# A change to a kernel

A Trainium2 kernel in Tile for eight cores. Each change is traced through the code before it is run; then its result is given, and at the end why.

## The inputs

From the reference program:

~~~python
kernel_name = 'mk_adj_resnorm_d1_adj_r2_eda5fe'
~~~

The reference program's inputs, by name, type and shape, before any split over the cores:

~~~text
x: bfloat16 [64, 128, 512]
adj: bfloat16 [64, 128, 128]
L0_gnn_n2e_q_w: bfloat16 [512, 512]
L0_gnn_n2e_q_b: bfloat16 [512]
L0_gnn_n2e_k_w: bfloat16 [512, 512]
L0_gnn_n2e_k_b: bfloat16 [512]
L0_gnn_n2e_v_w: bfloat16 [512, 512]
L0_gnn_n2e_v_b: bfloat16 [512]
L0_gnn_e2n_q_w: bfloat16 [512, 512]
L0_gnn_e2n_q_b: bfloat16 [512]
L0_gnn_e2n_k_w: bfloat16 [512, 512]
L0_gnn_e2n_k_b: bfloat16 [512]
L0_gnn_e2n_v_w: bfloat16 [512, 512]
L0_gnn_e2n_v_b: bfloat16 [512]
L0_gnn_norm1_g: bfloat16 [512]
L0_gnn_norm1_b: bfloat16 [512]
L0_gnn_norm2_g: bfloat16 [512]
L0_gnn_norm2_b: bfloat16 [512]
L0_gnn_norm3_g: bfloat16 [512]
L0_gnn_norm3_b: bfloat16 [512]
L0_gnn_ffn_w1: bfloat16 [2048, 512]
L0_gnn_ffn_b1: bfloat16 [2048]
L0_gnn_ffn_w2: bfloat16 [512, 2048]
L0_gnn_ffn_b2: bfloat16 [512]
~~~

## The kernel

This version passes the check below.

~~~python
from concourse import mybir
import concourse.bass as bass
import concourse.replica_groups as rg
from concourse.libnrt import PhysicalAddress
from concourse.masks import make_identity
BF = mybir.dt.bfloat16
F32 = mybir.dt.float32
ACT = mybir.ActivationFunctionType
OP = mybir.AluOpType
AX = mybir.AxisListType
ADD_MIN = None
NG = 8
P = 128
D = 512
H = 8
EPS = 1e-5
NEG = -1e30
T0 = 4
def input_shard_spec():
    ax = ("core_a", "core_b", "hbm")
    pre = "L0_gnn_"
    spec = {"x": (ax, None, None), "adj": (ax, None, None)}
    for nme in ("e2n_q_w", "e2n_k_w", "e2n_v_w"):
        spec[pre + nme] = (ax[:2], ax[2])
    spec[pre + "ffn_w1"] = (ax, None)
    spec[pre + "ffn_w2"] = (None, ax)
    spec[pre + "ffn_b1"] = (ax,)
    return spec
def kernel(tc, ins, outs):
    nc = tc.nc
    out = outs[0][:]
    W = {k[len("L0_gnn_"):]: v[:] for k, v in ins.items() if k.startswith("L0_gnn_")}
    x, adj = ins["x"][:], ins["adj"][:]
    import contextlib
    es = contextlib.ExitStack()
    with es:
        const = es.enter_context(tc.sbuf_pool(name="const", bufs=1))
        wp = es.enter_context(tc.sbuf_pool(name="wp", bufs=1))
        stg = es.enter_context(tc.sbuf_pool(name="stg", bufs=1))
        act = es.enter_context(tc.sbuf_pool(name="act", bufs=2))
        att = es.enter_context(tc.sbuf_pool(name="att", bufs=2))
        sml = es.enter_context(tc.sbuf_pool(name="sml", bufs=4))
        ps_s = es.enter_context(tc.psum_pool(name="ps_s", bufs=4))
        ps_t = es.enter_context(tc.psum_pool(name="ps_t", bufs=2))
        ps_m = es.enter_context(tc.psum_pool(name="ps_m", bufs=2))
        dram = es.enter_context(tc.tile_pool(name="dram", bufs=1, space=bass.MemoryType.DRAM))
        idb = const.tile([P, P], BF, name="idb")
        make_identity(nc, idb[:])
        warm = const.tile([P, 1], F32, name="warm")
        nc.vector.memset(warm[:], 0.0)
        wz = const.tile([P, D], BF, name="wz")
        nc.vector.memset(wz[:], 0.0)
        epst = const.tile([P, 1], F32, name="epst")
        nc.vector.memset(epst[:], EPS)
        mhalf = const.tile([P, 1], F32, name="mhalf")
        nc.gpsimd.memset(mhalf[:], -0.5)
        xn = const.tile([P, NG, D], BF, name="xn")
        xr = x.rearrange("g p f -> p g f")
        stage = act.tile([P, 16, D], BF, name="stage", tag="hT", bufs=1)
        def wsrc(name):
            return W[name].rearrange("(c p) i -> p c i", p=P)
        rowsA = ["n2e_q_b", "n2e_k_b"]
        rowsB = ["e2n_q_b", "e2n_k_b", "norm1_g", "norm1_b", "norm2_g", "norm2_b", "ffn_b1"]
        NA, NR = 8, 4 * 6 + 2 + 8
        NB = NR - NA
        vrowA = const.tile([NA, P], BF, name="vrowA")
        vrowB = att.tile([P, 4, P], BF, name="vrowB", tag="bb", bufs=1)[0:NB, 0, :]
        col = {}
        def load_rows(names, t, r0, base, eng):
            for nme in names:
                n = W[nme].shape[0] // P
                eng.dma_start(out=t[r0 - base:r0 - base + n, :], in_=W[nme].rearrange("(c p) -> c p", p=P))
                col[nme] = r0
                r0 += n
        bc = {}
        def load_bc(nme, eng):
            t = const.tile([P, D], BF, name="bc_" + nme)
            eng.dma_start(out=t[:], in_=W[nme].unsqueeze(0).to_broadcast([P, D]))
            bc[nme] = t
        xT = [const.tile([P, 4, D], BF, name=f"xT{h}") for h in range(2)]
        wT = {}
        for nme in ["n2e_q_w", "n2e_k_w", "n2e_v_w"]:
            wT[nme] = wp.tile([P, 4, D], BF, name="T_" + nme)
        WE, WF = 768, 2052
        mineE = wp.tile([P, WE], BF, name="mineE")
        mineF = wp.tile([P, WF], BF, name="mineF")
        allE = wp.tile([P, 8, WE], BF, name="allE")
        allF = wp.tile([P, 8, WF], BF, name="allF")
        raw = stage[:, 0:2, :].rearrange("p a (b f) -> p (a b) f", f=256)
        def load_T(dst, src):
            nc.sync.dma_start_transpose(out=dst, in_=src)
        xrows = x.rearrange("g p f -> (g p) f")
        load_rows(rowsA, vrowA, 0, 0, nc.scalar)
        load_T(xT[0][:, :, 0:256], xrows[0:256, :])
        load_T(wT["n2e_q_w"][:], W["n2e_q_w"])
        load_T(wT["n2e_k_w"][:], W["n2e_k_w"])
        adn = const.tile([P, NG, P], BF, name="adn")
        nc.scalar.dma_start(out=adn[:], in_=adj.rearrange("g p f -> p g f"))
        load_bc("n2e_v_b", nc.scalar)
        load_T(wT["n2e_v_w"][:], W["n2e_v_w"])
        load_T(xT[0][:, :, 256:512], xrows[256:512, :])
        sE = stg.tile([P, 3, 256], BF, name="sE")
        for k, nme in enumerate(("e2n_k_w", "e2n_v_w", "e2n_q_w")):
            nc.scalar.dma_start(out=sE[:, k, :], in_=W[nme])
        load_T(raw, W["ffn_w1"])
        load_T(mineF[:, 1024:2048].rearrange("p (c o) -> p c o", c=2), W["ffn_w2"])
        load_rows(rowsB, vrowB, NA, NA, nc.sync)
        nc.sync.dma_start(out=xn[:, 4:8, :], in_=xr[:, 4:8, :])
        nc.sync.dma_start(out=xn[:, 0:4, :], in_=xr[:, 0:4, :])
        for nme in ["e2n_v_b", "norm2_g", "norm2_b", "ffn_b2", "norm3_g", "norm3_b"]:
            load_bc(nme, nc.sync)
        PE, DVE, SCA, POOL, SP = (mybir.EngineType.PE, mybir.EngineType.DVE, mybir.EngineType.Activation, mybir.EngineType.Pool,
                                  mybir.EngineType.SP)
        evi = [0]
        def evac(dst, src):
            evi[0] += 1
            if evi[0] % 3 == 0:
                nc.scalar.activation(dst, src, ACT.Copy)
            else:
                nc.vector.tensor_copy(dst, src)
        vcol = const.tile([P, NR], F32, name="vcol")
        vcolb = const.tile([P, NR], BF, name="vcolb")
        def do_vcol(vrow, r0, n):
            pt = ps_t.tile([P, 8, P], BF, name="tp", tag="tp")
            nc.tensor.transpose(pt[:, 0, 0:n], vrow, idb[0:n, 0:n])
            nc.vector.tensor_copy(vcol[:, r0:r0 + n], pt[:, 0, 0:n])
            nc.vector.tensor_copy(vcolb[:, r0:r0 + n], pt[:, 0, 0:n])
        def vc(nme, c):
            k = col[nme] + c
            return vcol[:, k:k + 1]
        def w1_lhs(ic, f):
            return allF[:, f // 2, ic * 256 + (f % 2) * P:ic * 256 + (f % 2) * P + P]
        def w2_rhs(f):
            return allF[:, f // 2, 1024 + (f % 2) * D:1024 + (f % 2) * D + D]
        def k2_lhs(ic, oc):
            return allE[:, 2 * oc + ic // 2, (ic % 2) * 384:(ic % 2) * 384 + P]
        def v2_rhs(ic):
            return allE[:, ic // 2::2, (ic % 2) * 384 + P:(ic % 2) * 384 + 256]
        def q2_lhs(ic, oc):
            return allE[:, 2 * oc + ic // 2, (ic % 2) * 384 + 256:(ic % 2) * 384 + 384]
        def n2e_lhs(nme):
            return lambda ic, oc: wT[nme][:, ic, oc * P:(oc + 1) * P]
        mB = const.tile([P, NG, P], BF, name="mB")
        mBT = const.tile([P, NG, P], BF, name="mBT")
        r3 = const.tile([P, NG, D], BF, name="r3")
        b1r = const.tile([P, 8, 4], BF, name="b1r")
        b1c = const.tile([P, 16], F32, name="b1c")
        k2b = const.tile([P, 4], F32, name="k2b")
        v2b = const.tile([P, D], F32, name="v2b")
        cb2 = const.tile([P, D], BF, name="cb2")
        qT = [act.tile([P, 4, D], BF, name="qT", tag="qT") for h in range(2)]
        kT = [act.tile([P, 4, D], BF, name="kT", tag="kT") for h in range(2)]
        q2T = [act.tile([P, 4, D], BF, name="q2T", tag="q2T") for h in range(2)]
        k2T = [act.tile([P, 4, D], BF, name="k2T", tag="k2T") for h in range(2)]
        n1T = [act.tile([P, 4, D], BF, name="n1T", tag="n1T") for h in range(2)]
        n2T = [act.tile([P, 4, D], BF, name="n2T", tag="n2T") for h in range(2)]
        def xT_units(h):
            def one(g):
                pt = ps_t.tile([P, 4, 2, P], BF, name="tp", tag="tp")
                for k in range(2):
                    for c in range(4):
                        nc.tensor.transpose(pt[:, c, k, :], xn[:, h * 4 + g + k, c * P:(c + 1) * P], idb[:])
                evac(xT[h][:, :, g * P:(g + 2) * P], pt[:].rearrange("p c k f -> p c (k f)"))
            return [lambda g=g: one(g) for g in (0, 2)]
        def do_masks():
            nc.vector.tensor_scalar(out=mB[:], in0=adn[:], scalar1=0.0, scalar2=NEG, op0=OP.is_le, op1=OP.mult)
            pt = ps_t.tile([P, NG, P], BF, name="tp", tag="tp")
            for g in range(NG):
                nc.tensor.transpose(pt[:, g, :], mB[:, g, :], idb[:])
            nc.vector.tensor_copy(mBT[:], pt[:])
        def proj_units(dst, wt, src, bias, pr):
            ts = slice(pr * 256, pr * 256 + 256)
            def one(o2):
                pm = ps_m.tile([P, 2, 256], F32, name="mm", tag="mm")
                for k in range(2):
                    for ic in range(4):
                        nc.tensor.matmul(pm[:, k, :], lhsT=wt(ic, o2 * 2 + k), rhs=src[:, ic, ts],
                                         start=(ic == 0), stop=(ic == 3))
                for k in range(2):
                    nc.scalar.activation(dst[:, o2 * 2 + k, ts], pm[:, k, :], ACT.Identity, bias=bias(o2 * 2 + k))
            return [lambda o2=o2: one(o2) for o2 in range(2)]
        def e2n_bias():
            b0 = col["norm1_b"]
            bb = att.tile([P, 4, P], BF, name="bb", tag="bb", bufs=1)
            nc.gpsimd.tensor_copy(out=bb[:], in_=vcolb[:, b0:b0 + 4].unsqueeze(2).to_broadcast([P, 4, P]))
            pm = ps_m.tile([P, D], F32, name="mm", tag="mm")
            for oc in range(4):
                for ic in range(4):
                    nc.tensor.matmul(pm[:, oc:oc + 1], lhsT=k2_lhs(ic, oc), rhs=vcolb[:, b0 + ic:b0 + ic + 1],
                                     start=(ic == 0), stop=(ic == 3))
            kb = col["e2n_k_b"]
            nc.vector.tensor_tensor(out=k2b[:], in0=pm[:, 0:4], in1=vcol[:, kb:kb + 4], op=OP.add)
            pm = ps_m.tile([P, D], F32, name="mm", tag="mm")
            for ic in range(4):
                nc.tensor.matmul(pm[:], lhsT=bb[:, ic, :], rhs=v2_rhs(ic), start=(ic == 0), stop=(ic == 3))
            nc.vector.tensor_tensor(out=v2b[:], in0=pm[:], in1=bc["e2n_v_b"][:], op=OP.add)
        def e2n_gain(ic):
            kv = allE[:, ic // 2::2, (ic % 2) * 384:(ic % 2) * 384 + 256]
            nc.vector.tensor_scalar(out=kv, in0=kv, scalar1=vc("norm1_g", ic), scalar2=None, op0=OP.mult)
        def prep_E():
            pt = ps_t.tile([P, 8, P], BF, name="tp", tag="tp")
            for j in range(2):
                for k in range(3):
                    nc.tensor.transpose(pt[:, 3 * j + k, :], sE[:, k, j * P:(j + 1) * P], idb[:])
            nc.vector.tensor_copy(mineE[:], pt[:, 0:6, :].rearrange("p a b -> p (a b)"))
        def prep_F():
            b0, kb = col["norm2_b"], col["ffn_b1"]
            pm = ps_m.tile([P, D], F32, name="mm", tag="mm")
            for c in range(2):
                for ic in range(4):
                    nc.tensor.matmul(pm[:, c:c + 1], lhsT=raw[:, ic, c * P:(c + 1) * P],
                                     rhs=vcolb[:, b0 + ic:b0 + ic + 1], start=(ic == 0), stop=(ic == 3))
            b1 = sml.tile([P, 2], F32, name="b1", tag="b1")
            nc.vector.tensor_tensor(out=b1[:], in0=pm[:, 0:2], in1=vcol[:, kb:kb + 2], op=OP.add)
            nc.vector.tensor_copy(mineF[:, 2048:2050], b1[:])
            nc.vector.tensor_tensor(out=mineF[:, 2050:2052], in0=b1[:], in1=mineF[:, 2048:2050], op=OP.subtract)
            for ic in range(4):
                nc.vector.tensor_scalar(out=mineF[:, ic * 256:(ic + 1) * 256], in0=raw[:, ic, :],
                                        scalar1=vc("norm2_g", ic), scalar2=None, op0=OP.mult)
        class Att:
            def __init__(self, kind, g):
                self.kind, self.g = kind, g
                self.normed = False
                self.hf, self.gi = divmod(g, 4)
                self.ts = slice(self.gi * P, (self.gi + 1) * P)
                if kind == 1:
                    self.q, self.k, self.mask, self.wv, self.src = qT[self.hf], kT[self.hf], mBT, (lambda ic: wT["n2e_v_w"][:, ic, :]), xT[self.hf]
                else:
                    self.q, self.k, self.mask, self.wv, self.src = q2T[self.hf], k2T[self.hf], mB, v2_rhs, n1T[self.hf]
            def scores(self):
                self.sc = [ps_s.tile([P, 4, P], F32, name="sc", tag="sc") for _ in range(2)]
                self.nmx = sml.tile([P, H], F32, name="nmx", tag="nmx")
                self.sm = sml.tile([P, H], F32, name="sm", tag="sm")
                for a in range(2):
                    r = slice(64 * a, 64 * a + 64)
                    for c in range(4):
                        nc.tensor.matmul(self.sc[a][:, c, :], lhsT=self.q[r, c, self.ts], rhs=self.k[r, c, self.ts],
                                         start=True, stop=True)
            def maskmax(self, half):
                for c in (2 * half, 2 * half + 1):
                    for a in range(2):
                        h = 2 * c + a
                        nc.vector.tensor_tensor_reduce(out=self.sc[a][:, c, :], in0=self.sc[a][:, c, :],
                                                       in1=self.mask[:, self.g, :], scale=-0.125, scalar=3e38,
                                                       op0=OP.add, op1=OP.min, accum_out=self.nmx[:, h:h + 1])
            def vproj(self, pool, tag):
                self.v = att.tile([P, D], BF, name="v", tag="v", bufs=3)
                pm = pool.tile([P, D], F32, name="pv", tag=tag)
                for ic in range(4):
                    nc.tensor.matmul(pm[:], lhsT=self.src[:, ic, self.ts], rhs=self.wv(ic),
                                     start=(ic == 0), stop=(ic == 3))
                vb = bc["n2e_v_b"] if self.kind == 1 else v2b
                nc.vector.tensor_tensor(out=self.v[:], in0=pm[:], in1=vb[:], op=OP.add)
            def exp(self, a):
                if a == 0:
                    self.w = att.tile([P, 2, 4, P], BF, name="w", tag="w")
                for c in range(4):
                    h = 2 * c + a
                    nc.scalar.activation(self.w[:, a, c, :], self.sc[a][:, c, :], ACT.Exp, bias=self.nmx[:, h:h + 1],
                                         scale=-1.0, accum_out=self.sm[:, h:h + 1])
            def wtrans_dma(self, a):
                if a == 0:
                    self.wt = att.tile([P, 2, 4, P], BF, name="wt", tag="wt")
                nc.sync.dma_start_transpose(out=self.wt[:, a], in_=self.w[:, a].rearrange("p c f -> p (c f)"))
            def wtrans(self):
                self.pt = ps_t.tile([P, 2, 4, P], BF, name="tp", tag="tp")
                for a in range(2):
                    for c in range(4):
                        nc.tensor.transpose(self.pt[:, a, c, :], self.w[:, a, c, :], idb[:])
                self.wt = att.tile([P, 2, 4, P], BF, name="wt", tag="wt")
                nc.vector.tensor_copy(self.wt[:], self.pt[:])
            def recip(self):
                self.rs = sml.tile([P, H], F32, name="rs", tag="rs")
                nc.vector.reciprocal(self.rs[:], self.sm[:])
            def av(self, pool, tag):
                self.pav = pool.tile([P, H, 64], F32, name="av", tag=tag)
                for h in range(H):
                    nc.tensor.matmul(self.pav[:, h, :], lhsT=self.wt[:, h % 2, h // 2, :],
                                     rhs=self.v[:, h * 64:(h + 1) * 64], start=True, stop=True)
            def zmul(self):
                self.z = att.tile([P, D], F32, name="z", tag="z")
                nc.vector.tensor_tensor(out=self.z[:].rearrange("p (h d) -> p h d", h=H), in0=self.pav[:],
                                        in1=self.rs[:].unsqueeze(2).to_broadcast([P, H, 64]), op=OP.mult)
            def resid(self):
                nc.gpsimd.tensor_tensor(out=self.z[:], in0=self.z[:], in1=xn[:, self.g, :], op=OP.add)
            def bn(self):
                if self.normed:
                    return
                self.normed = True
                self.mv = sml.tile([P, 2], F32, name="mv", tag="mv")
                self.rstd = sml.tile([P, 1], F32, name="rstd", tag="rstd")
                ln_stats(self.z[:], self.mv, self.rstd)
            def apply(self):
                self.n = att.tile([P, D], BF, name="n1", tag="n1")
                nc.vector.tensor_scalar(out=self.n[:], in0=self.z[:], scalar1=self.mv[:, 0:1], scalar2=self.rstd[:],
                                        op0=OP.subtract, op1=OP.mult)
            def to_T(self, dma):
                dst = (n1T if self.kind == 1 else n2T)[self.hf][:, :, self.ts]
                if dma:
                    nc.sync.dma_start_transpose(out=dst, in_=self.n[:])
                    return
                pt = ps_t.tile([P, 4, P], BF, name="tp", tag="tp")
                for c in range(4):
                    nc.tensor.transpose(pt[:, c, :], self.n[:, c * P:(c + 1) * P], idb[:])
                nc.vector.tensor_copy(dst, pt[:])
            def mk_r3(self):
                if self.kind == 2:
                    g = self.g
                    nc.gpsimd.tensor_tensor(out=r3[:, g, :], in0=self.n[:], in1=bc["norm2_g"][:], op=OP.mult)
                    nc.gpsimd.tensor_tensor(out=r3[:, g, :], in0=r3[:, g, :], in1=cb2[:], op=OP.add)
        def ln_stats_act(z, mv, rstd):
            st = sml.tile([P, 6], F32, name="st", tag="st")
            nc.vector.bn_stats(st[:], z)
            nc.vector.bn_aggr(mv[:], st[:])
            sd = sml.tile([P, 1], F32, name="sd", tag="sd")
            nc.scalar.activation(sd[:], mv[:, 1:2], ACT.Sqrt, bias=epst[:])
            return sd
        def ln_stats(z, mv, rstd):
            st = sml.tile([P, 6], F32, name="st", tag="st")
            nc.vector.bn_stats(st[:], z)
            nc.vector.bn_aggr(mv[:], st[:])
            nc.gpsimd.tensor_scalar(out=rstd[:], in0=mv[:, 1:2], scalar1=EPS, scalar2=None, op0=OP.add)
            nc.gpsimd.tensor_tensor(out=rstd[:], in0=rstd[:], in1=mhalf[:], op=OP.pow)
        def ln(z, dst):
            mv = sml.tile([P, 2], F32, name="mv", tag="mv")
            rstd = sml.tile([P, 1], F32, name="rstd", tag="rstd")
            ln_stats(z, mv, rstd)
            nc.vector.tensor_scalar(out=dst, in0=z, scalar1=mv[:, 0:1], scalar2=rstd[:], op0=OP.subtract, op1=OP.mult)
        def run(units):
            for u in units:
                u()
        fq = []
        def fill(n):
            for _ in range(n):
                if fq:
                    fq.pop(0)()
        order = [(1, g) for g in range(NG)] + [(2, g) for g in range(NG)]
        jobs = [Att(k, g) for k, g in order]
        def J(i):
            return jobs[i] if 0 <= i < len(jobs) else None
        hTs = [None, None]
        def ffn1_units(hf):
            hTs[hf] = act.tile([P, 16, D], BF, name="hT", tag="hT", bufs=1)
            def one(f, pr):
                ts = slice(pr * 256, pr * 256 + 256)
                pm = ps_m.tile([P, 256], F32, name="mm", tag="mm")
                for ic in range(4):
                    nc.tensor.matmul(pm[:], lhsT=w1_lhs(ic, f), rhs=n2T[hf][:, ic, ts],
                                     start=(ic == 0), stop=(ic == 3))
                nc.scalar.activation(hTs[hf][:, f, ts], pm[:], ACT.Gelu, bias=b1c[:, f:f + 1])
            return [lambda f=f, pr=pr: one(f, pr) for pr in range(2) for f in range(16)]
        zf = [None] * NG
        def ffn2_units(g, pool, tag, ident):
            hf, gi = divmod(g, 4)
            st = {}
            def piece(q):
                if q == 0:
                    st["pm"] = pool.tile([P, D], F32, name="y", tag=tag)
                    if ident:
                        nc.tensor.matmul(st["pm"][:], lhsT=idb[:], rhs=r3[:, g, :], start=True, stop=False)
                for f in range(q * 4, q * 4 + 4):
                    nc.tensor.matmul(st["pm"][:], lhsT=hTs[hf][:, f, gi * P:(gi + 1) * P], rhs=w2_rhs(f),
                                     start=(f == 0 and not ident), stop=(f == 15))
                if q == 3 and ident:
                    zf[g] = st["pm"]
                elif q == 3:
                    zf[g] = att.tile([P, D], F32, name="zf", tag="zf", bufs=4)
                    nc.vector.tensor_tensor(out=zf[g][:], in0=st["pm"][:], in1=r3[:, g, :], op=OP.add)
            return [lambda q=q: piece(q) for q in range(4)]
        def slot(t, f1=1, f2=1):
            a, b, c, d = J(t), J(t - 1), J(t - 2), J(t - 3)
            dma = t >= T0
            if not dma:
                if a:
                    a.scores()
                if b:
                    b.exp(0)
                    b.exp(1)
                if a:
                    a.maskmax(0)
                if c:
                    c.av(ps_m, "mm")
                    c.zmul()
                    c.resid()
                if d:
                    d.apply()
                    d.mk_r3()
                if a:
                    a.vproj(ps_m, "mm")
                    a.maskmax(1)
                fill(f1)
                if c:
                    c.bn()
                if d:
                    d.to_T(False)
                if b:
                    b.wtrans()
                    b.recip()
                fill(f2)
                return
            pool, tag = ps_t, "tp"
            if a:
                a.scores()
            if b:
                b.exp(0)
                b.wtrans_dma(0)
                b.exp(1)
                b.wtrans_dma(1)
            if a:
                a.maskmax(0)
                a.vproj(pool, tag)
                a.maskmax(1)
            if d:
                d.bn()
            if c:
                c.av(pool, tag)
            fill(f1)
            if c:
                c.zmul()
                c.resid()
            if d:
                d.apply()
                d.to_T(True)
                d.mk_r3()
            if b:
                b.recip()
            fill(f2)
        def xb(g):
            nc.vector.tensor_tensor(out=xn[:, g, :], in0=xn[:, g, :], in1=bc["norm3_b"][:], op=OP.add)
        class Fin:
            def __init__(self, g):
                self.g = g
            def s1(self):
                g = self.g
                self.mv = sml.tile([P, 2], F32, name="mv", tag="mv")
                self.rstd = sml.tile([P, 1], F32, name="rstd", tag="rstd")
                if g < 4:
                    ln_stats(zf[g][:], self.mv, self.rstd)
                else:
                    self.sd = ln_stats_act(zf[g][:], self.mv, self.rstd)
            def s2(self):
                g = self.g
                n3 = att.tile([P, D], BF, name="n3", tag="n1")
                nc.vector.scalar_tensor_tensor(out=n3[:], in0=zf[g][:], scalar=self.mv[:, 0:1], in1=bc["norm3_g"][:],
                                               op0=OP.subtract, op1=OP.mult)
                if g >= 4:
                    nc.vector.reciprocal(self.rstd[:], self.sd[:])
                self.t = att.tile([P, D], BF, name="t", tag="t")
                nc.vector.scalar_tensor_tensor(out=self.t[:], in0=n3[:], scalar=self.rstd[:], in1=xn[:, g, :],
                                               op0=OP.mult, op1=OP.add)
                self.mv2 = sml.tile([P, 2], F32, name="mv2", tag="mv2")
                self.rstd2 = sml.tile([P, 1], F32, name="rstd2", tag="rstd2")
                if g < 4:
                    ln_stats(self.t[:], self.mv2, self.rstd2)
                else:
                    self.sd2 = ln_stats_act(self.t[:], self.mv2, self.rstd2)
            def s3(self):
                if self.g >= 4:
                    nc.vector.reciprocal(self.rstd2[:], self.sd2[:])
                nc.vector.tensor_scalar(out=r3[:, self.g, :], in0=self.t[:], scalar1=self.mv2[:, 0:1],
                                        scalar2=self.rstd2[:], op0=OP.subtract, op1=OP.mult)
            def s4(self):
                g = self.g
                y = r3[:, g, :]
                for arm in tc.SwitchCoreId([mybir.EngineType.Pool, mybir.EngineType.SP], n=128):
                    lg = arm.logical
                    r = lg % 8
                    base = lg - r
                    root = PhysicalAddress.from_phys(rg.logical_to_physical_core_id(base, arm.node_id_4), node_id=arm.node_id_4)
                    if r == 0:
                        nc.sync.dma_start(out=out[g], in_=y)
                        if g == 0:
                            cc.wait_entry_barrier(synchronizes=[recv[g][:]])
                        tot = 0
                        for k in range(1, 8):
                            ph = rg.logical_to_physical_core_id(base + k, arm.node_id_4)
                            tot += bin(rg.get_dma_mask_from_physical(ph, root.phys)).count("1")
                        cc.wait_inc(cc.sems[g], tot, acquire=[recv[g][:]])
                        dst = out.rearrange("(r g) p f -> r g p f", g=NG)[1:8, g]
                        nc.sync.dma_start(out=dst, in_=recv[g][:])
                    else:
                        cc.remote_dma(recv[g][r - 1], y, remote_sem=cc.sems[g], pid=root.pnc, routing_id=root.rid,
                                      dma_engine_mask=rg.get_dma_mask_from_physical(arm.pa.phys, root.phys))
        recv = [dram.tile([7, P, D], BF, name=f"recv{g}") for g in range(NG)]
        with tc.collective(replica_groups=[list(range(8))], shared_outs=[allE[:], allF[:]] + [r[:] for r in recv],
                           sems=NG + 2) as cc, tc.manual_schedule(engines={PE, DVE, SCA, POOL, SP}):
            def qk(p):
                h, pr = divmod(p, 2)
                return (proj_units(qT[h], n2e_lhs("n2e_q_w"), xT[h], lambda c: vc("n2e_q_b", c), pr)
                        + proj_units(kT[h], n2e_lhs("n2e_k_w"), xT[h], lambda c: vc("n2e_k_b", c), pr))
            def qk2(p):
                h, pr = divmod(p, 2)
                return (proj_units(q2T[h], q2_lhs, xT[h], lambda c: vc("e2n_q_b", c), pr)
                        + proj_units(k2T[h], k2_lhs, n1T[h], lambda c: k2b[:, c:c + 1], pr))
            nc.scalar.activation(warm[:], warm[:], ACT.Exp)
            pw = ps_s.tile([P, D], F32, name="pw", tag="sc")
            for _ in range(8):
                nc.tensor.matmul(pw[:], lhsT=wz[:, 0:P], rhs=wz[:], start=True, stop=True)
            do_vcol(vrowA[:], 0, NA)
            run(qk(0))
            do_masks()
            fq += qk(1)
            slot(0, 1, 1)
            prep_E()
            do_vcol(vrowB, NA, NB)
            prep_F()
            inc = cc.remote_dma_broadcast_einops(allE[:], mineE[:], remote_sem=cc.sems[NG], repeat="R p f -> S p R f")
            cc.wait_inc(cc.sems[NG], inc, acquire=[allE[:]])
            inc = cc.remote_dma_broadcast_einops(allF[:], mineF[:], remote_sem=cc.sems[NG + 1], repeat="R p f -> S p R f")
            cc.wait_inc(cc.sems[NG + 1], inc, acquire=[allF[:]])
            fq += xT_units(1) + qk(2)
            slot(1, 2, 1)
            nc.gpsimd.tensor_tensor(out=cb2[:], in0=bc["norm2_b"][:], in1=bc["ffn_b2"][:], op=OP.add)
            slot(2, 2, 1)
            fq += qk(3)
            nc.sync.dma_start(out=b1r[:], in_=allF[:, :, 2048:2052])
            slot(3, 1, 1)
            e2n_bias()
            e2n_gain(0)
            slot(4)
            e2n_gain(1)
            e2n_gain(2)
            slot(5)
            e2n_gain(3)
            nc.vector.tensor_tensor(out=b1c[:].rearrange("p (r c) -> p r c", c=2), in0=b1r[:, :, 0:2],
                                    in1=b1r[:, :, 2:4], op=OP.add)
            for p in range(4):
                fq += qk2(p)
                slot(6 + 2 * p)
                slot(7 + 2 * p)
            slot(14)
            fq += ffn1_units(0)
            fill(99)
            for g in range(4):
                xb(g)
                fq += ffn2_units(g, ps_m, "mm", False)
            fin = [Fin(g) for g in range(NG)]
            slot(15, 1, 2)
            slot(16, 1, 3)
            fin[0].s1()
            slot(17, 1, 3)
            fin[0].s2()
            fin[1].s1()
            slot(18, 5, 0)
            fin[0].s3()
            fin[0].s4()
            fin[1].s2()
            hu = ffn1_units(1)
            run(hu[:3])
            fin[2].s1()
            fin[1].s3()
            fin[1].s4()
            fin[2].s2()
            fin[3].s1()
            run(hu[3:6])
            fin[2].s3()
            fin[2].s4()
            fin[3].s2()
            run(hu[6:9])
            fin[3].s3()
            fin[3].s4()
            for g in range(4, NG):
                xb(g)
            run(hu[9:])
            for g in range(4, NG):
                run(ffn2_units(g, ps_s, "sc", True))
                fin[g].s1()
                fin[g].s2()
                fin[g].s3()
                fin[g].s4()
~~~

## The check

Each version is built for the chip and then run in the instruction-level simulator with its race detector on. The run must end, and the outputs must be finite and agree with the reference within bounds. A version can fail by a data race, a semaphore race, a deadlock, NaN or inf, wrong values, a read of memory that it has not written, or a refusal by the build. The simulator fills memory that was never written with NaN and refuses most reads of bytes that still belong to an earlier tile. Tile gives a tile its slot at its first write; tiles of one tag take their slots in the order in which the code first writes them, while other ready work may be reordered; a deadlock over slots is found when the kernel is built.

## Change 1, to the kernel above

~~~diff
--- before.py
+++ after.py
@@ -91,17 +91,17 @@
             nc.sync.dma_start_transpose(out=dst, in_=src)
         xrows = x.rearrange("g p f -> (g p) f")
         load_rows(rowsA, vrowA, 0, 0, nc.scalar)
+        adn = const.tile([P, NG, P], BF, name="adn")
+        sE = stg.tile([P, 3, 256], BF, name="sE")
         load_T(xT[0][:, :, 0:256], xrows[0:256, :])
         load_T(wT["n2e_q_w"][:], W["n2e_q_w"])
         load_T(wT["n2e_k_w"][:], W["n2e_k_w"])
-        adn = const.tile([P, NG, P], BF, name="adn")
-        nc.scalar.dma_start(out=adn[:], in_=adj.rearrange("g p f -> p g f"))
-        load_bc("n2e_v_b", nc.scalar)
+        nc.sync.dma_start(out=adn[:], in_=adj.rearrange("g p f -> p g f"))
         load_T(wT["n2e_v_w"][:], W["n2e_v_w"])
         load_T(xT[0][:, :, 256:512], xrows[256:512, :])
-        sE = stg.tile([P, 3, 256], BF, name="sE")
+        load_bc("n2e_v_b", nc.scalar)
         for k, nme in enumerate(("e2n_k_w", "e2n_v_w", "e2n_q_w")):
-            nc.scalar.dma_start(out=sE[:, k, :], in_=W[nme])
+            nc.sync.dma_start(out=sE[:, k, :], in_=W[nme])
         load_T(raw, W["ffn_w1"])
         load_T(mineF[:, 1024:2048].rearrange("p (c o) -> p c o", c=2), W["ffn_w2"])
         load_rows(rowsB, vrowB, NA, NA, nc.sync)
@@ -183,17 +183,20 @@
             b0 = col["norm1_b"]
             bb = att.tile([P, 4, P], BF, name="bb", tag="bb", bufs=1)
             nc.gpsimd.tensor_copy(out=bb[:], in_=vcolb[:, b0:b0 + 4].unsqueeze(2).to_broadcast([P, 4, P]))
-            pm = ps_m.tile([P, D], F32, name="mm", tag="mm")
-            for oc in range(4):
+            def keys():
+                pm = ps_m.tile([P, D], F32, name="mm", tag="mm")
+                for oc in range(4):
+                    for ic in range(4):
+                        nc.tensor.matmul(pm[:, oc:oc + 1], lhsT=k2_lhs(ic, oc), rhs=vcolb[:, b0 + ic:b0 + ic + 1],
+                                         start=(ic == 0), stop=(ic == 3))
+                kb = col["e2n_k_b"]
+                nc.vector.tensor_tensor(out=k2b[:], in0=pm[:, 0:4], in1=vcol[:, kb:kb + 4], op=OP.add)
+            def values():
+                pm = ps_m.tile([P, D], F32, name="mm", tag="mm")
                 for ic in range(4):
-                    nc.tensor.matmul(pm[:, oc:oc + 1], lhsT=k2_lhs(ic, oc), rhs=vcolb[:, b0 + ic:b0 + ic + 1],
-                                     start=(ic == 0), stop=(ic == 3))
-            kb = col["e2n_k_b"]
-            nc.vector.tensor_tensor(out=k2b[:], in0=pm[:, 0:4], in1=vcol[:, kb:kb + 4], op=OP.add)
-            pm = ps_m.tile([P, D], F32, name="mm", tag="mm")
-            for ic in range(4):
-                nc.tensor.matmul(pm[:], lhsT=bb[:, ic, :], rhs=v2_rhs(ic), start=(ic == 0), stop=(ic == 3))
-            nc.vector.tensor_tensor(out=v2b[:], in0=pm[:], in1=bc["e2n_v_b"][:], op=OP.add)
+                    nc.tensor.matmul(pm[:], lhsT=bb[:, ic, :], rhs=v2_rhs(ic), start=(ic == 0), stop=(ic == 3))
+                nc.vector.tensor_tensor(out=v2b[:], in0=pm[:], in1=bc["e2n_v_b"][:], op=OP.add)
+            return [keys, values]
         def e2n_gain(ic):
             kv = allE[:, ic // 2::2, (ic % 2) * 384:(ic % 2) * 384 + 256]
             nc.vector.tensor_scalar(out=kv, in0=kv, scalar1=vc("norm1_g", ic), scalar2=None, op0=OP.mult)
@@ -343,7 +346,8 @@
             hTs[hf] = act.tile([P, 16, D], BF, name="hT", tag="hT", bufs=1)
             def one(f, pr):
                 ts = slice(pr * 256, pr * 256 + 256)
-                pm = ps_m.tile([P, 256], F32, name="mm", tag="mm")
+                pool, tag = ((ps_m, "mm"), (ps_t, "tp"))[f % 2]
+                pm = pool.tile([P, 256], F32, name="mf", tag=tag)
                 for ic in range(4):
                     nc.tensor.matmul(pm[:], lhsT=w1_lhs(ic, f), rhs=n2T[hf][:, ic, ts],
                                      start=(ic == 0), stop=(ic == 3))
@@ -367,7 +371,7 @@
                     zf[g] = att.tile([P, D], F32, name="zf", tag="zf", bufs=4)
                     nc.vector.tensor_tensor(out=zf[g][:], in0=st["pm"][:], in1=r3[:, g, :], op=OP.add)
             return [lambda q=q: piece(q) for q in range(4)]
-        def slot(t, f1=1, f2=1):
+        def slot(t, f1=1, f2=1, f0=0):
             a, b, c, d = J(t), J(t - 1), J(t - 2), J(t - 3)
             dma = t >= T0
             if not dma:
@@ -412,6 +416,7 @@
                 a.maskmax(1)
             if d:
                 d.bn()
+            fill(f0)
             if c:
                 c.av(pool, tag)
             fill(f1)
@@ -514,19 +519,20 @@
             slot(2, 2, 1)
             fq += qk(3)
             nc.sync.dma_start(out=b1r[:], in_=allF[:, :, 2048:2052])
+            fq += e2n_bias()
             slot(3, 1, 1)
-            e2n_bias()
+            slot(4, 1, 2)
+            slot(5, 1, 2)
             e2n_gain(0)
-            slot(4)
             e2n_gain(1)
-            e2n_gain(2)
-            slot(5)
-            e2n_gain(3)
             nc.vector.tensor_tensor(out=b1c[:].rearrange("p (r c) -> p r c", c=2), in0=b1r[:, :, 0:2],
                                     in1=b1r[:, :, 2:4], op=OP.add)
             for p in range(4):
                 fq += qk2(p)
                 slot(6 + 2 * p)
+                if p == 0:
+                    e2n_gain(2)
+                    e2n_gain(3)
                 slot(7 + 2 * p)
             slot(14)
             fq += ffn1_units(0)
@@ -535,10 +541,10 @@
                 xb(g)
                 fq += ffn2_units(g, ps_m, "mm", False)
             fin = [Fin(g) for g in range(NG)]
-            slot(15, 1, 2)
-            slot(16, 1, 3)
+            slot(15, 1, 1, 1)
+            slot(16, 0, 0, 4)
             fin[0].s1()
-            slot(17, 1, 3)
+            slot(17, 0, 0, 4)
             fin[0].s2()
             fin[1].s1()
             slot(18, 5, 0)
~~~

### Trace

1. Hunks in order.
 - Loads: `adn` and `sE` are allocated earlier. The `adn` load and the three `sE` loads move from `nc.scalar` to `nc.sync`, and `load_bc("n2e_v_b")` moves later on `nc.scalar`.
 - `e2n_bias`: `bb` is still filled at the call, but the matmuls become two closures, `keys` and `values`, using tag `mm` and writing `k2b` and `v2b`.
 - `ffn1_units`: the PSUM tile alternates between `ps_m`/`mm` and `ps_t`/`tp` by `f % 2`.
 - `slot` gains `f0`, a fill between `d.bn()` and `c.av`.
 - Main sequence: the closures are queued before slot 3, slots 4 and 5 fill 1+2, gains 0 and 1 follow slot 5, and gains 2 and 3 follow slot 6.
 - Tail: slots 15, 16 and 17 have new fill counts.

2. Loads. `adn` is written by `nc.sync.dma_start(out=adn[:], ...)` and first read by `do_masks`, which is later in the code. `sE` is written by three DMAs before `prep_E` reads it. Both tiles exist before their DMA lines. Can a plain copy between transposes on SP corrupt them? The Trainium skill's DMA page says that a transpose beside ordinary DMAs needs nothing, while two transposing streams must be serialised. Every transpose here is still issued from `nc.sync`, so there is one stream. The copies convert no dtype, since the same bytes already went through a hardware queue from `nc.scalar`. `bc["n2e_v_b"]` is still loaded before slot 0's `vproj`.

3. `bb` slot. Tag `bb` has `bufs=1` and is shared with `vrowB`. The last reader of `vrowB` is `do_vcol(vrowB, NA, NB)`, after slot 0. The new tile is first written by `nc.gpsimd.tensor_copy(out=bb[:], ...)` at the call before slot 3, and its input `vcolb` was written by that `do_vcol`. No third `bb` tile exists, so holding it until slot 5 blocks nobody. Both operands are in SBUF, which is legal for GpSimd.

4. Queue count by hand. `fq += qk(1)` gives 4, and slot 0 pops 2, leaving 2. Adding `xT_units(1) + qk(2)` (2+4) gives 8. Slot 1 pops 3, leaving 5, and slot 2 pops 3, leaving 2 (the key units of `qk(2)`). Adding `qk(3)` gives 6, and the two closures give 8.
 - Slot 3 pops the two key units of `qk(2)`, so `qT[1]` and `kT[1]` columns 0:256 are written before slot 4's scores for g=4.
 - Slot 4 pops three units of `qk(3)`.
 - Slot 5 pops the last `qk(3)` unit at f1, then `keys` and `values` at f2.
 The queue is then empty, and slot 6's scores for g=6 find columns 256:512 written.

5. Do `keys` and `values` read weights already multiplied by the gain? `e2n_gain` rewrites `allE` in place, and the biases need the plain weights. Both closures are emitted in slot 5, and `e2n_gain(0)` comes after `slot(5, 1, 2)`. The DVE write therefore follows the PE reads as a tracked write-after-read, and all four chunks are read plain.

6. Are gains 2 and 3 too late? With p=0, `fq += qk2(0)` puts q, q, k, k into an empty queue. Slot 6 pops 1+1, the two q units, which read columns 256:384 of each block through `q2_lhs`. The gain touches only 0:256. Then `e2n_gain(2)` and `e2n_gain(3)` run, and slot 7 pops the k units. These read scaled `k2_lhs` and `k2b` (slot 5). Job 8's `vproj` in slot 8 reads `v2_rhs` and `v2b`, both complete. For p=3 the units are popped in slots 12 and 13, before job 14 scores in slot 14.

7. Closure PSUM. From slot 4 on, `vproj` and `av` use `tp`, so `mm` belongs to the fills. In slot 5 the last projection, `keys` and `values` make three `mm` tiles over two slots. The first is freed by ACT `Identity`, the next two by DVE adds. Those adds follow `b.recip()` in DVE order, and `recip` needs `exp` sums already issued on ACT. None of these waits on a later PE instruction. `keys` runs its four column groups one after another in the bank, so no group is reopened after another's start flag.

8. `ffn1` over `tp`. The tile is 256 F32 = 1 KiB, inside a 2 KiB bank, and the bank total stays 4+2+2 = 8. Does some held `tp` tile wait on it? Ahead of `fill(99)`, slot 14 has already emitted `c.zmul()` for its `av` and the add for its `vproj`, and the queue was empty then. The 32 units go f=0 `mm`, f=1 `tp`, f=2 `mm`, f=3 `tp`; f=5 waits for the Gelu of f=1, which ACT issues in order. The later `hu` batches start after slot 18; the last `av` was in slot 17 and its `zmul` is issued. PE writes and ACT reads of a bank are ordered by tracked dependencies, so no collision arises.

9. Tail fills. Sixteen `ffn2` pieces are queued. Slot 15 pops 1+1+1 = 3, slot 16 pops 4, slot 17 pops 4 and slot 18 pops 5: 16, the same sum as 3+4+4+5 before. `zf[0]` is made by the fourth pop, in slot 16, before `fin[0].s1()`. `zf[1]` comes at the eighth, in slot 17, before `fin[1].s1()`. `zf[2]` and `zf[3]` come in slot 18. All readers of `hTs[0]` are emitted before `run(hu[:3])` writes the shared `hT` slot.

10. Could `f0` stall an in-order queue? In slot 16 the fill adds PE pieces plus one DVE add ahead of `c.av` and `zmul`. The pieces need `hTs[0]`, `allF` and `r3[:, 0, :]`, the last written by `mk_r3` in slot 11. The DVE add needs only those PE pieces, which precede `c.av` on PE. The two `mm` tiles are released by such adds, so no cycle forms. `f0` is inside the `t >= T0` path only, and only slots 15 to 17 pass it.

11. `b1c` is still computed before its first use in `ffn1_units(0)`, and `b1r` is loaded before slot 3. Semaphore lines and the remote copies are untouched. SBUF allocations are the same tiles.

12. Weighing. The riskiest new access is the deferred bias read of `allE` against the in-place gains. It is closed by the count that empties `fq` in slot 5 ahead of `e2n_gain(0)`. Next is the `tp` sharing in `ffn1`, closed because no `av` tile is open there. No fault was met, so the forecast is a pass.

Verdict before the run: it passes the check (chance of passing: 90 in 100).

### Result

The version passed the check.

## Why change 1 passed

A near version read memory that it had not written, or went out of bounds:

~~~text
concourse.bass_interp.WorkerFailure: Worker process crashed during simulation: 1 (exit code 1), 2 (exit code 1), 3 (exit code 1), 4 (exit code 1), 5 (exit code 1), 6 (exit code 1), 7 (exit code 1), 8 (exit code 1)
Worker 1 raised RuntimeError: Attempt to read data for sbuf tensor k2T_203 (id: 49) accessed memory that's uninitialized
(The other workers' errors are in this exception's `raised`, and on stderr.)
~~~

From that version to this one:

~~~diff
--- before.py
+++ after.py
@@ -522,5 +522,5 @@
             fq += e2n_bias()
             slot(3, 1, 1)
-            slot(4, 1, 1)
+            slot(4, 1, 2)
             slot(5, 1, 2)
             e2n_gain(0)
~~~

Rule, from the code and the message: `fill` pops a first-in-first-out list, so a unit must be popped before the slot whose scores read its output.

Before slot 3, `fq` holds 8 units: two key units of `qk(2)`, four of `qk(3)`, then `keys` and `values`. Slot 3 pops 2, `slot(4, 1, 2)` 3 and `slot(5, 1, 2)` 3, leaving none. `qk2(0)` then enters an empty list. Slot 6 pops its two q units and slot 7 its two k units, so `k2T[0]` columns 0:256 are written before slot 8, where job 8 (kind 2, g=0) reads columns 0:128 of them in `scores`.

With `slot(4, 1, 1)` one unit stays behind: slot 5 ends with `values` queued, slot 6 pops `values` and one q unit, and slot 7 pops a q and a k unit. The last k unit, which writes chunks 2 and 3 of `k2T[0]`, comes only after slot 8's scores. This fits "sbuf tensor k2T_203 ... accessed memory that's uninitialized"; that the read is job 8's is likely, since the message names only the tensor.

By the code, `values` would there also follow `e2n_gain(0)` and `e2n_gain(1)`, so `v2b` would be built from scaled chunks; no run shows that effect separately.

On a chip. No chip run of this version is shown, and a pass in the simulator leaves that open.

The trace in hindsight. Steps 4 to 6 decided it: 8 units before slot 3, pops of 2, 3 and 3, an empty `fq` after slot 5, then q units in slot 6 and k units in slot 7. The near version's failure on `k2T` bears out that this count has no spare pop. Step 12 named the gain on `allE` as the riskiest access; the same emptied queue closes that and the `k2T` read. The tail sum 3+4+4+5 = 16 also recounts. The pass settles in simulation the doubts on sharing `tp` in `ffn1_units` and on `f0` stalling a queue.

To carry over. When units are added to a first-in-first-out fill list, recount the pops of every slot up to the first reader of each later unit's output. One pop too few delays everything queued behind it.
